# A change to a kernel

A Trainium2 kernel in raw Bass. Each change is traced through the code before it is run; then its result is given, and at the end why.

## The inputs

From the reference program:

~~~python
kernel_name = 'mk_prb_d2_jaxref_r8_4e878e'
~~~

The reference program's inputs, by name, type and shape:

~~~text
L0_attn_x: float32 [16, 512, 128]
L0_attn_W_DQ: float32 [64, 8]
L0_attn_W_UQ: float32 [8, 64]
L0_attn_W_DKV: float32 [128, 8]
L0_attn_W_UKV: float32 [16, 128]
L0_attn_W_QR: float32 [64, 8]
L0_attn_W_KR: float32 [64, 8]
L0_attn_W_O: float32 [8, 8]
L0_attn_q_norm_w: float32 [8]
L0_attn_k_norm_w: float32 [8]
L0_ffn_W_r: float32 [128, 128]
L0_ffn_W_k: float32 [128, 128]
L0_ffn_W_v: float32 [128, 128]
L0_ffn_mu_r: float32 [128]
L0_ffn_mu_k: float32 [128]
L1_attn_w_qkv: float32 [128, 384]
L1_attn_w_proj: float32 [128, 128]
L1_attn_b_proj: float32 [128]
L1_ffn_fc1_A: float32 [32, 128, 64]
L1_ffn_fc1_B: float32 [32, 64, 512]
L1_ffn_fc2_A: float32 [32, 512, 64]
L1_ffn_fc2_B: float32 [32, 64, 128]
L1_ffn_fc1_logits: float32 [32]
L1_ffn_fc2_logits: float32 [32]
~~~

## The kernel

This version passes the check below. Parts that the changes do not touch are left out, as marked.

~~~python
import collections
import math
from contextlib import ExitStack
from itertools import zip_longest
import numpy as np
import concourse.bass as bass
from concourse import mybir
F32 = mybir.dt.float32
BF16 = mybir.dt.bfloat16
I32 = mybir.dt.int32
U16 = mybir.dt.uint16
ALU = mybir.AluOpType
ACT = mybir.ActivationFunctionType
AX_X = mybir.AxisListType.X
P = 128
NB, T, D = 16, 512, 128
H, HD = 16, 8
NT = T // P
G = 4
NG = H // G
FF = 512
NF = FF // P
PRIM, RANK = 32, 64
NC = PRIM * RANK // P
VW, PAIR = 32, 2
NPAIR = NG // PAIR
ACC = VW // PAIR
SCALE = float(HD) ** -0.5
LN_EPS = 1e-5
RMS_EPS = 1.1920929e-07
NEG = -1e30
TWO_MINUS_ONES = -(1.0 + 0xBF80 / 2.0 ** 23)
PHI = (1.0 + math.sqrt(5.0)) / 2.0
GELU_C, GELU_K = 0.7978845608028654, 0.044715
Q_PARTS = (0, 0, 1, 0, 1, 2)
K_PARTS = (0, 1, 0, 2, 1, 0)
TERMS = len(Q_PARTS)
BROW = 48
BIAS_ROWS = 4 * 3
MROW = BROW + BIAS_ROWS
KROWS = MROW + 2
E, HALF = 2, P // 2
STACK_DMAS = 2 * E * TERMS
MROW_DMAS = 2
FIRST, LAST = -2, NB
COMPOSE_FROM = 24
BOTH = 3
ST_BANKS, MAX_BANKS = 3, 4
PACKS = {
    0: (((0, 0),), ((2, 0), (2, 2)), ((0, 1),), ((1, 0), (3, 0)), ((0, 2),), ((1, 1), (3, 1)), ((0, 3),),
        ((2, 1), (2, 3)), ((1, 2), (3, 2)), ((1, 3), (3, 3))),
    1: tuple(((kt, j),) for kt in range(NT) for j in (1, 0, 3, 2)),
}
TILES = [[(p, pack, tile) for p, pack in enumerate(PACKS[layer]) for tile in pack] for layer in range(2)]
PACK_ROWS = len(PACKS[0])
EXPS = [len(PACKS[layer]) for layer in range(2)]
def beside_tiles(layer):
    seen, order = collections.Counter(), []
    for _, _, (kt, j) in TILES[layer]:
        e, qt = 1 - j % E, NT - 1 - kt
        order.append((e + E * seen[e, qt], qt))
        seen[e, qt] += 1
    return order
BESIDE = [beside_tiles(layer) for layer in range(2)]
def max_blocks(i):
    _, pack, tile = TILES[0][i]
    qt = BESIDE[0][i][1]
    if qt == 1:
        column, diagonal = 2 * P * pack.index(tile), (P, 3 * P)
    elif qt == NT - 1:
        column, diagonal = 0, (3 * P,)
    else:
        column, diagonal = (0 if qt == 2 else 3 * P), (2 * P, 3 * P)
    return column, (diagonal if tile == pack[-1] else None)
def max_column(j, qt):
    return 2 * NT * (j % E) + NT * (j // E) + qt
def place(layer, kt, j):
    if layer == 1:
        return G * kt + j, 0, T
    width = T - P * kt
    row, column = {0: (j, 0), 1: (G + j, 0), 3: (G + j, T - P), 2: (2 * G + j % 2, 2 * P * (j // 2))}[kt]
    return row, column, width
WORK_USES = {
    0: {"MT0": (2, 0, 0), "FR": (6, 0, 1), "FK": (9, 0, 1), "XT": (14, 0, 2), "FV": (15, 0, 1),
        "OA": (16, 0, -1), "MT1": (19, 0, 0), "PJ0": (22, 0, 2), "PJ1": (24, 0, 2), "PJ2": (27, 0, 2),
        "PJ3": (31, 0, 2), "MT2": (32, 0, 0), "FT": (35, 0, 1), "QT": (47, 1, 2), "OB": (49, 0, 0),
        "MT3": (54, 0, 1), "KT": (59, 1, 2)},
    1: {"H0": (3, 0, 1), "MT0": (4, 0, 0), "H1": (9, 0, 1), "H2": (15, 0, 1), "MT1": (17, 0, 0),
        "OA": (19, 0, -1), "XT": (21, 0, 2), "AT": (25, 0, -1), "H3": (28, 0, 1), "PR": (30, 0, -1),
        "VP": (33, 0, 1), "MT2": (35, 0, 0), "QT": (42, 1, 2), "KT": (44, 2, 2), "OB": (48, 0, 0),
        "Y0": (53, 0, 1), "Y1": (57, 0, 1), "MT3": (59, 0, 1), "Y2": (61, 0, 1), "Y3": (62, 0, 1)},
}
BY_DVE = ("OA", "OB", "FV", "QT", "KT", "PR")
OTHER_WORK = {
    0: {"MIX": (2, 1), "LN": (3, 2), "NORM": (7, 2), "VALUES": (15, 1), "POST": (21, -1),
        "STORE": (26, -1), "SQUARE": (32, 2), "MEAN": (35, 2), "ROOT": (38, 2), "SCALE_QK": (43, 2)},
    1: {"LN": (3, 2), "NORM": (18, 2), "BESIDE": (22, -1), "STORE": (34, -1)},
}
def bf16_parts(x):
    parts, left = [], np.asarray(x, np.float64)
    for _ in range(3):
        bits = left.astype(np.float32).view(np.uint32)
        bits = ((bits + 0x7FFF + ((bits >> 16) & 1)) >> 16).astype(np.uint32)
        parts.append(bits.astype(np.uint16))
        left = left - (bits << 16).view(np.float32).astype(np.float64)
    return parts
# ... lines 107 to 113 left out
    def sign_bits(x):
        return np.where(x > 0, 0x3F80, np.where(x < 0, 0xBF80, 0)).astype(np.uint16)
# ... lines 116 to 125 left out
    def __init__(self, layer, number, i=None):
        self.layer, self.number, self.i = layer, number, i
    def has(self, off):
        return 0 <= self.number + off < NB
    def parity(self, off):
        return (self.number + off) % 2
    def due(self, name, slot):
        at = {**WORK_USES[self.layer], **OTHER_WORK[self.layer]}[name]
        return at[0] == slot and self.has(at[-1])
    def out(self, name, slot, more=0):
        at, later, off = WORK_USES[self.layer][name]
        return at + later + more == slot and self.has(off)
    def after(self, name, slot, later):
        at, off = OTHER_WORK[self.layer][name]
        return at + later == slot and self.has(off)
    def count(self, per, extra=0, off=0):
        fixed = per * (self.number + off) + extra
        return fixed if self.i is None else self.i * (2 * per) + fixed
    def packs(self, layer, u, number, off=0):
        return EXPS[layer] * (NG * (self.number + off) + u) + number
    def use(self, key):
        return USES[self.layer, self.number, key]
Use = collections.namedtuple("Use", "ring bank before full taken")
def slots_in_order():
    for n in range(FIRST, LAST + 1 - BOTH):
        yield from ((Body(0, n), slot) for slot in range(NG * NT * G))
    for n in range(BOTH):
        for slot in range(NG * NT * G):
            yield Body(0, LAST + 1 - BOTH + n), slot
            yield Body(1, FIRST + n), slot
    for n in range(FIRST + BOTH, LAST + 1):
        yield from ((Body(1, n), slot) for slot in range(NG * NT * G))
# ... lines 158 to 160 left out
    def add(key, ring, layer, semaphore, full=None):
        counts[layer, semaphore] += 1
        at = len(rings[ring])
        before = rings[ring][at - banks[ring]] if at >= banks[ring] else None
        taken = (layer, semaphore, counts[layer, semaphore])
        rings[ring].append(taken)
        uses[key] = Use(ring, at % banks[ring], before, full, taken[1:])
    for body, slot in slots_in_order():
        layer, u, i = body.layer, slot // (NT * G), slot % (NT * G)
# ... lines 170 to 182 left out
USES = ring_uses()
def run(body):
    for _ in body:
        pass
def run_first_layer(eng, body):
    for n in range(FIRST + 2, LAST + 1 - BOTH):
        run(body(Body(0, n)))
def run_both_layers(body):
    for n in range(BOTH):
        for _ in zip_longest(body(Body(0, LAST + 1 - BOTH + n)), body(Body(1, FIRST + n))):
            pass
def run_second_layer(eng, body):
    for n in range(FIRST + BOTH, LAST + 1):
        run(body(Body(1, n)))
def wait(eng, sem, value):
    if not isinstance(value, int) or value > 0:
        eng.wait_ge(sem, value)
def wait_apart(eng, sem, value, passed):
    if not isinstance(value, int):
        eng.wait_ge(sem, value)
        eng.sem_inc(passed, 1)
    elif value > 0:
        eng.wait_ge(sem, value)
def build(nc, a, out):
    x_in = a["L0_attn_x"]
    x1_dram = nc.dram_tensor("x1_between_layers", (NB, T, D), F32).ap()
    parts_dram = nc.dram_tensor("parts_scratch", (2, 3, P, T), BF16).ap()
    x_src = {0: x_in, 1: x1_dram}
    x_dst = {0: x1_dram.rearrange("b t d -> (b t) d"), 1: out.rearrange("b t d -> (b t) d")}
# ... lines 212 to 217 left out
    with ExitStack() as ctx:
        def sb(name, shape, dt=F32):
            return ctx.enter_context(nc.sbuf_tensor(name, shape, dt))
        def sem(name):
            return ctx.enter_context(nc.semaphore(name))
        s1 = ctx.enter_context(nc.psum_tensor("scores_for_max", [P, MAX_BANKS, T], F32))
        st = ctx.enter_context(nc.psum_tensor("scores_transposed", [P, ST_BANKS, T], F32))
        acc = ctx.enter_context(nc.psum_tensor("pv_acc", [P, T], F32))
# ... lines 226 to 234 left out
        x_tile = sb("x_tile", [P, NT, D])
        xn = sb("xn", [P, NT, D])
        x_res = sb("x_res", [P, NT, D])
        x_new = sb("x_new", [P, NT, D])
# ... lines 239 to 241 left out
        ffn = sb("ffn", [P, 2, NT, D])
        rest = sb("rest", [P, 2, T])
        fa = sb("fa", [P, T])
        fb = sb("fb", [P, T])
        fc = sb("fc", [P, T])
        fd = sb("fd", [P, T])
        stats = sb("stats", [P, NT, 6])
        mv = sb("mv", [P, NT, 2])
        rstd = sb("rstd", [P, NT])
        sqr = sb("sqr", [P, NT, 2 * P])
        ssq = sb("ssq", [P, NT * 32])
        rrms = sb("rrms", [P, NT * 32])
        maxs = sb("maxs", [P, 2, G * NT])
        msp = sb("msp", [P, 2, G * NT], BF16)
        mT = sb("mT", [2 * G * NT, P], BF16)
        rsum = sb("rsum", [P, NT * G * PAIR])
        half = sb("minus_half", [P, NT * 32])
        ident = sb("ident", [P, P])
# ... lines 260 to 263 left out
        blocks = sb("blocks", [P, P])
        near_bias = sb("near_bias", [P, NT, P])
        slots_now = sb("slots_now", [P, 2, NT], I32)
        a_batch = sb("a_batch", [P, NT], I32)
        wcat = sb("wcat", [P, 4, P])
        wrkv = sb("wrkv", [P, 3, P])
        mu = sb("mu", [P, 4])
        normw = sb("normw", [P, 2, HD])
        wqkv = sb("wqkv", [P, 3 * P])
        wproj = sb("wproj", [P, P])
        bproj = sb("bproj", [P, P])
        w1 = sb("w1", [P, FF])
        w2 = sb("w2", [P, NF, D])
# ... lines 277 to 291 left out
        rep_chain = sem("rep_chain")
        passed = sem("passed")
        ready = sem("ready")
        S = []
        for layer in range(2):
# ... lines 297 to 307 left out
        ENGINES = 5
        SETUP_LOADS, LATER_LOADS = 18, 10
        def border(eng, n):
            eng.drain().then_inc(ready, 1)
            eng.wait_ge(ready, ENGINES * n)
# ... lines 313 to 316 left out
        def load_for_compose(eng, n):
            stage, name = compose_loads[n]
            eng.dma_start(stage.rearrange("p (c n) -> p c n", c=NC),
                          a[name].rearrange("(c p) n -> p c n", p=P)).then_inc(compose_in[n], 16)
# ... lines 321 to 360 left out
                def load_bias(side, p):
                    for e in range(E):
                        row = HALF * e + BROW
                        sp.dma_start((qs, ks)[side][p][row:row + BIAS_ROWS, :, :].bitcast(U16),
                                     bias_dram[side].unsqueeze(1).broadcast_to([BIAS_ROWS, H // E, T])
                                     ).then_inc(bias_in, 16)
                def load_x(of, batch):
                    if of == 1:
                        sp.wait_ge(S[0]["xn_done"], NT * NB)
                        sp.wait_ge(S[0]["x_stored"], 16 * NT * (batch + 1))
                    wait(sp, S[of]["xn_done"], NT * batch)
                    sp.dma_start(x_tile[:], x_src[of][batch].rearrange("(t p) f -> p t f", p=P)
                                 ).then_inc(S[of]["x_loaded"], 16)
# ... lines 374 to 429 left out
        def _(pe):
# ... lines 431 to 442 left out
            def compose_first(slot):
                c = (slot - COMPOSE_FROM) // 2
                if slot < COMPOSE_FROM or slot % 2 or c >= NC:
                    return
                if c == 0:
                    pe.wait_ge(setup_dve, 6)
                    pe.wait_ge(compose_in[1], 16)
                last = mm(acc[:], stage_a1[:, P * c:P * c + P], stage_b1[:, FF * c:FF * c + FF],
                          start=(c == 0), stop=(c == NC - 1))
                if c == NC - 1:
                    last.then_inc(setup_pe, 1)
            def compose_second(slot):
                f, c = slot // NC, slot % NC
                if slot == 0:
                    pe.wait_ge(setup_dve, 7)
                    pe.wait_ge(stage_free, 1)
                    pe.wait_ge(compose_in[2], 16)
                last = mm(acc[:, P * f:P * f + P], stage_a2[:, FF * c + P * f:FF * c + P * f + P],
                          stage_b2[:, P * c:P * c + P], start=(c == 0), stop=(c == NC - 1))
                if slot == NF * NC - 1:
                    last.then_inc(setup_pe, 1)
            def body(B):
                s, layer = S[B.layer], B.layer
                def claim(key):
                    use = B.use(key) if isinstance(key, str) else key
                    if use.before:
                        layer_, semaphore, count = use.before
                        pe.wait_ge(S[layer_][semaphore], count)
                    return (st, s1)[use.ring][:, use.bank, :]
                def taken_out(name):
                    pe.wait_ge(s[B.use(name).taken[0]], B.use(name).taken[1])
# ... lines 474 to 542 left out
                def other(slot):
                    u, full = slot // 16, s["work_full"]
                    mo, mu_ = (u + 1) // NG, (u + 1) % NG
                    for name, oo, pair in (("OA", -1, 1), ("OB", 0, 0)):
                        if B.due(name, slot):
                            work = claim(name)
                            pe.wait_ge(s["acc_taken"], B.count(NPAIR, pair + 1, oo))
                            for qt in range(NT):
                                last = tr(work[:, P * qt:P * qt + P], accS[:, P * qt:P * qt + P], ident[:])
                            last.then_inc(full, 1)
                    if B.due(f"MT{u}", slot):
                        work = claim(f"MT{u}")
                        pe.wait_ge(s["msplit"], B.count(2 * NG, 2 * mu_ + 2, mo))
                        tr(work[0:2 * G * NT, 0:P // 2].bitcast(BF16), msp[:].rearrange("p a b -> p (a b)"),
                           identb[:]).then_inc(full, 1)
                    if B.due("XT", slot):
                        work = claim("XT")
                        pe.wait_ge(s["xn_done"], B.count(NT, NT, 2))
                        for t in range(NT):
                            last = tr(work[:, P * t:P * t + P], xn[:, t, :], ident[:])
                        last.then_inc(full, 1)
                    if layer == 0:
                        for n, name in enumerate(("FR", "FK")):
                            if B.due(name, slot):
                                work = claim(name)
                                pe.wait_ge(s["mix_done"], B.count(4, 2 * n + 2, 1))
                                mm(work, wrkv[:, n, :], (fa, fb)[n][:], start=True, stop=True).then_inc(full, 1)
                        if B.due("FV", slot):
                            work = claim("FV")
                            pe.wait_ge(s["kact_done"], B.count(1, 1, 1))
                            mm(work, wrkv[:, 2, :], fd[:], start=True, stop=True).then_inc(full, 1)
                        for t in range(NT):
                            if B.due(f"PJ{t}", slot):
                                work = claim(f"PJ{t}")
                                if t == 0:
                                    taken_out("XT")
                                mm(work, xnT[:, B.parity(2), 1 + P * t:1 + P * t + P],
                                   wcat[:].rearrange("p a n -> p (a n)"), start=True, stop=True).then_inc(full, 1)
                        if B.due("FT", slot):
                            work = claim("FT")
                            taken_out("FV")
                            for t in range(NT):
                                last = tr(work[:, P * t:P * t + P], fa[:, P * t:P * t + P], ident[:])
                            last.then_inc(full, 1)
                        for side, name in enumerate(("QT", "KT")):
                            if B.due(name, slot):
                                work = claim(name)
                                if side == 0:
                                    pe.wait_ge(s["rms"], B.count(4, 4, 2))
                                else:
                                    pe.wait_ge(s["k_done"], B.count(2, 2, 2))
                                for t in range(NT):
                                    last = tr(work[:, P * t:P * t + P], big[:, t, P * side:P * side + P], ident[:])
                                last.then_inc(full, 1)
                    else:
                        for f in range(NF):
                            if B.due(f"H{f}", slot):
                                work = claim(f"H{f}")
                                mm(work, w1[:, P * f:P * f + P], xnT[:, B.parity(1), 1:T + 1],
                                   start=True, stop=True).then_inc(full, 1)
                        if B.due("AT", slot):
                            work = claim("AT")
# ... lines 605 to 663 left out
        def _(act):
# ... lines 665 to 671 left out
            def body(B):
                s, layer = S[B.layer], B.layer
                full, taken = s["work_full"], s["act_taken"]
                def filled(name):
                    act.wait_ge(full, B.use(name).full)
                    return (st, s1)[B.use(name).ring][:, B.use(name).bank, :]
                def other(slot):
                    u = slot // 16
                    mo, mu_ = (u + 1) // NG, (u + 1) % NG
                    if B.out(f"MT{u}", slot):
                        work = filled(f"MT{u}")
                        if layer == 1 and B.number == FIRST + 1:
                            act.wait_ge(S[0]["mrow_loaded"], NG * 16 * MROW_DMAS * NB)
                        wait(act, s["mrow_loaded"], B.count(NG * 16 * MROW_DMAS, 16 * MROW_DMAS * mu_, mo))
                        fn(mT[:], work[0:2 * G * NT, 0:P // 2].bitcast(BF16), ACT.Copy).then_inc(taken, 1)
                    if B.out("XT", slot):
                        work = filled("XT")
                        fn(xnT[:, B.parity(2), 1:T + 1], work, ACT.Copy).then_inc(taken, 1)
                    for side, name in enumerate(("QT", "KT")):
                        if B.due(name, slot):
                            first_part(side)
                        if B.out(name, slot, 1):
                            second_part(side)
                    if layer == 0:
                        if B.out("FR", slot):
                            work = filled("FR")
                            fn(fc[:], work, ACT.Tanh, scale=0.5).then_inc(taken, 1)
                        if B.out("FK", slot):
                            work = filled("FK")
                            fn(fd[:], work, ACT.Relu).then_inc(taken, 1)
                        for t in range(NT):
                            if B.out(f"PJ{t}", slot):
                                work = filled(f"PJ{t}")
                                if t == 0:
                                    wait(act, s["vals_done"], B.count(1, 0, 2))
                                fn(big[:, t, :], work, ACT.Copy).then_inc(taken, 1)
                        if B.due("VALUES", slot):
                            wait(act, s["pv_done"], B.count(NG * NT, 0))
                            fn(vals[:, B.parity(1), :, :, 0:HD],
                               big[:, :, 3 * P:4 * P].rearrange("p t (h d) -> p t h d", h=H), ACT.Copy
                               ).then_inc(s["vals_done"], 1)
                        if B.out("FT", slot):
                            work = filled("FT")
                            if B.has(-1):
                                act.wait_ge(s["post"], B.count(2, 2, -1))
                            fn(ffn[:, B.parity(1)].rearrange("p t d -> p (t d)"), work, ACT.Copy, scale=0.5
                               ).then_inc(taken, 1)
                        if B.due("SQUARE", slot):
                            act.wait_ge(taken, B.use("PJ3").taken[1])
                            fn(sqr[:], big[:, :, 0:2 * P], ACT.Square).then_inc(s["sq_done"], 1)
                        if B.due("ROOT", slot):
                            act.wait_ge(s["rms"], B.count(4, 3, 2))
                            fn(rrms[:], ssq[:], ACT.Sqrt).then_inc(s["root_done"], 1)
                    else:
                        for f in range(NF):
                            if B.out(f"H{f}", slot):
                                work = filled(f"H{f}")
                                wait(act, s["hidden_done"], B.count(NF, f, 1))
                                fn(fd[:], work, ACT.Copy)
                                fn(fa[:], work, ACT.Square, scale=GELU_K ** 0.5).then_inc(taken, 1)
                            if B.out(f"H{f}", slot, 3):
                                act.wait_ge(s["gelu"], B.count(NF, f + 1, 1))
                                fn(fc[:], fb[:], ACT.Tanh, scale=GELU_C).then_inc(s["tanh_done"], 1)
                        if B.out("AT", slot):
                            work = filled("AT")
                            fn(attT[:], work, ACT.Copy).then_inc(taken, 1)
                        if B.out("VP", slot):
                            work = filled("VP")
# ... lines 740 to 752 left out
                def first_part(side):
                    work = filled(("QT", "KT")[side])
                    if layer == 1 and B.number == FIRST:
                        act.wait_ge(S[0]["parts_stored"], 32 * NB)
                    wait(act, s["parts_stored"], B.count(32, 0, 2))
                    fn(parts[:, side, 0, :], work, ACT.Copy).then_inc(s["part0_done"], 1)
                def second_part(side):
                    act.wait_ge(s["dve_taken"], B.use(("QT", "KT")[side]).taken[1])
                    fn(parts[:, side, 1, :], rest[:, side], ACT.Copy).then_inc(s["part1_done"], 1)
# ... lines 762 to 796 left out
        def _(dve):
            v = nc.vector
            def weigh(l):
                dve.wait_ge(compose_in[3 * l], 16)
                rows = (stage_a1, stage_b2)[l].rearrange("p (c n) -> p c n", c=NC)
                v.tensor_tensor(rows, rows, lcol[:, l, :].unsqueeze(2).broadcast_to([P, NC, P]),
                                ALU.mult).then_inc(setup_dve, 1)
            def set_up():
# ... lines 805 to 826 left out
                for l in range(2):
                    for two, rows in enumerate((slice(0, 64), slice(64, P))):
                        own = lall[rows, l, :].rearrange("p (c two) -> p two c", two=2)[:, two, :]
                        last = v.tensor_scalar(lcol[rows, l, :], own, lst[rows, l, 3:4], None, ALU.mult)
                last.then_inc(rep_chain, 1)
                dve.wait_ge(rep_chain, 3)
                dve.wait_ge(setup_pe, 2)
                v.tensor_tensor(wcat[:], s1[:, 0, :].rearrange("p (a n) -> p a n", a=4),
                                blocks[:].unsqueeze(1).broadcast_to([P, 4, P]), ALU.mult)
                v.tensor_tensor(normw[:, 1, :], normw[:, 0, :], normw[:, 1, :], ALU.mult).then_inc(rep_chain, 1)
                dve.wait_ge(rep_chain, 4)
                other_map = wcat[:, 2, :].rearrange("p (h d) -> p h d", h=H)
                v.tensor_tensor(other_map, other_map, normw[:, 0, :].unsqueeze(1).broadcast_to([P, H, HD]), ALU.mult)
                v.memset(xnT[:, :, 0:1], 0.0).then_inc(setup_dve, 1)
                weigh(0)
            def before_second_body():
                weigh(1)
                dve.wait_ge(setup_pe, 3)
                v.tensor_copy(w1[:], acc[:]).then_inc(stage_free, 1)
                dve.wait_ge(later_in, 16 * LATER_LOADS)
                v.tensor_scalar(mu[:, 2:4], mu[:, 0:2], -1.0, 1.0, ALU.mult, ALU.add).then_inc(rep_chain, 1)
                dve.wait_ge(rep_chain, 5)
            def after_second_body():
                dve.wait_ge(setup_pe, 4)
                v.tensor_scalar(w2[:].rearrange("p f d -> p (f d)"), acc[:], 0.5, None, ALU.mult
                                ).then_inc(stage_free, 1)
                v.memset(vals[:, 1], 0.0).then_inc(rep_chain, 1)
                dve.wait_ge(rep_chain, 6)
                v.memset(vals[:, 1, :, :, HD:HD + 1].rearrange("p t h d -> p (t h) d"), 1.0
                         ).then_inc(stage_free, 1)
            def body(B):
                s, layer = S[B.layer], B.layer
                full, taken = s["work_full"], s["dve_taken"]
                def filled(name):
                    dve.wait_ge(full, B.use(name).full)
                    return (st, s1)[B.use(name).ring][:, B.use(name).bank, :]
                def link(op, name, per, n, off):
                    op.then_inc(s[name], 1)
                    dve.wait_ge(s[name], B.count(per, n, off))
                def other(slot):
                    u = slot // 16
                    for name, oo, pair in (("OA", -1, 1), ("OB", 0, 0)):
                        if B.out(name, slot):
                            work = filled(name)
                            heads = work.rearrange("p (x c) -> p x c", c=ACC)
                            if B.has(-1):
                                before = Body(layer, B.number - 1).use("OB") if name == "OA" else B.use("OA")
                                dve.wait_ge(taken, before.taken[1])
                            link(v.reciprocal(rsum[:], heads[:, :, HD]), "rec", NPAIR, pair + 1, oo)
                            if pair == 0 and layer == 0 and B.has(oo - 1):
                                dve.wait_ge(s["post"], B.count(2, 2, oo - 1))
                            if pair == 0 and layer == 1 and B.number + oo == 0:
                                dve.wait_ge(S[0]["post"], 2 * NB)
                            for n in range(PAIR):
                                first = G * HD * (PAIR * pair + n)
                                last = v.tensor_tensor(
# ... lines 883 to 885 left out
                                    .unsqueeze(3).broadcast_to([P, NT, G, HD]), ALU.mult)
                            last.then_inc(taken, 1)
                    if B.due("LN", slot):
                        dve.wait_ge(s["x_loaded"], B.count(16, 16, 2))
                        for t in range(NT):
                            last = v.bn_stats(stats[:, t, :], x_tile[:, t, :])
                        last.then_inc(s["ln"], 1)
                        wait_apart(dve, s["ln"], B.count(3, 1, 2), passed)
                        for t in range(NT):
                            last = v.bn_aggr(mv[:, t, :], stats[:, t, :])
                        link(last, "ln", 3, 2, 2)
                        v.tensor_scalar(mv[:, :, 1], mv[:, :, 1], LN_EPS, None, ALU.add).then_inc(s["ln"], 1)
                    if B.due("NORM", slot):
                        dve.wait_ge(s["pow_ln"], B.count(1, 1, 2))
                        for t in range(NT):
                            v.tensor_scalar(xn[:, t, :], x_tile[:, t, :], mv[:, t, 0:1], rstd[:, t:t + 1],
                                            ALU.subtract, ALU.mult).then_inc(s["xn_done"], 1)
                    for side, name in enumerate(("QT", "KT")):
                        if B.out(name, slot):
                            leave_rest(side)
                    if layer == 0:
                        if B.due("MIX", slot):
                            xt = xnT[:, B.parity(1), :]
                            for n, mix in enumerate((fa, fb)):
                                link(v.tensor_scalar(mix[:], xt[:, 1:T + 1], mu[:, n:n + 1], None, ALU.mult),
                                     "mix_done", 4, 2 * n + 1, 1)
                                v.scalar_tensor_tensor(out=mix[:], in0=xt[:, 0:T], scalar=mu[:, 2 + n:3 + n],
                                                       in1=mix[:], op0=ALU.mult, op1=ALU.add
                                                       ).then_inc(s["mix_done"], 1)
                        if B.out("FV", slot):
                            work = filled("FV")
                            v.scalar_tensor_tensor(out=fa[:], in0=fc[:], scalar=1.0, in1=work,
                                                   op0=ALU.add, op1=ALU.mult).then_inc(taken, 1)
                        if B.due("MEAN", slot):
                            dve.wait_ge(s["sq_done"], B.count(1, 1, 2))
                            link(v.reduce_sum(ssq[:].rearrange("p (t x) -> p t x", t=NT),
                                              sqr[:].rearrange("p t (x d) -> p t x d", d=HD), AX_X),
                                 "rms", 4, 1, 2)
# ... lines 924 to 946 left out
                def leave_rest(side):
                    work = filled(("QT", "KT")[side])
                    if layer == 1 and B.number == FIRST:
                        dve.wait_ge(S[0]["part2_done"], 2 * NB)
                    dve.wait_ge(s["part0_done"], B.count(2, side + 1, 2))
                    v.tensor_tensor(rest[:, side], work, parts[:, side, 0, :], ALU.subtract).then_inc(taken, 1)
                def gelu_inner(f):
                    dve.wait_ge(s["act_taken"], B.use(f"H{f}").taken[1])
                    v.scalar_tensor_tensor(out=fb[:], in0=fa[:], scalar=1.0, in1=fd[:], op0=ALU.add,
                                           op1=ALU.mult).then_inc(s["gelu"], 1)
                def gelu_outer(f):
                    dve.wait_ge(s["tanh_done"], B.count(NF, f + 1, 1))
                    if f == 0 and B.number == FIRST + 1:
                        dve.wait_ge(S[0]["vals_done"], NB)
                    v.scalar_tensor_tensor(out=big[:, f, :], in0=fc[:], scalar=1.0, in1=fd[:],
                                           op0=ALU.add, op1=ALU.mult).then_inc(s["hidden_done"], 1)
                def reduce_tiles(of, su, m):
                    bank, column = of.use(("max", su, m)).bank, max_column(*BESIDE[1][m])
                    if m % 2 == 0 and of.use(("max", su, m + 1)).bank == bank + 1:
                        return
                    dve.wait_ge(s["s1_ready"], of.packs(1, su, m + 1))
                    if m % 2 == 1 and of.use(("max", su, m - 1)).bank == bank - 1:
                        column = max_column(*BESIDE[1][m - 1])
                        v.reduce_max(maxs[:, su % 2, :].rearrange("p (e x) -> p e x", e=E)[:, :, column],
                                     s1[:, bank - 1:bank + 1, :], AX_X).then_inc(s["red_done"], 2)
                    else:
                        v.reduce_max(maxs[:, su % 2, column:column + 1], s1[:, bank, :], AX_X
                                     ).then_inc(s["red_done"], 1)
# ... lines 975 to 1016 left out
        def _(pool):
# ... lines 1018 to 1021 left out
            def clear_first_buffers():
                g.memset(vals[:, 0], 0.0).then_inc(setup_pool, 1)
                g.memset(stacks[:, :, 0, :].bitcast(F32), 0.0).then_inc(setup_pool, 1)
                g.memset(stacks[:, :, 1, :].bitcast(F32), TWO_MINUS_ONES).then_inc(setup_pool, 1)
                pool.wait_ge(setup_pool, 4)
                g.memset(vals[:, 0, :, :, HD:HD + 1].rearrange("p t h d -> p (t h) d"), 1.0).then_inc(setup_pool, 1)
                pool.wait_ge(setup_pool, 5)
            def body(B):
                s, layer = S[B.layer], B.layer
                def third_part(side):
                    pool.wait_ge(s["part1_done"], B.count(2, side + 1, 2))
                    g.tensor_tensor(parts[:, side, 2, :], rest[:, side], parts[:, side, 1, :],
                                    ALU.subtract).then_inc(s["part2_done"], 1)
                def store():
                    first = B.i is None and B.number == 1
                    if not first:
                        wait(pool, s["x_stored"], B.count(16 * NT, 0, -1))
                        g.tensor_tensor(slots_now[:, layer, :], slots_now[:, layer, :], a_batch[:], ALU.add
                                        ).then_inc(s["slots_moved"], 1)
                        wait_apart(pool, s["slots_moved"], B.count(1, 0, -1), passed)
                    if layer == 0:
                        pool.wait_ge(s["post"], B.count(2, 2, -1))
                    else:
                        pool.wait_ge(s["dve_taken"], B.use("PR").taken[1])
                    for t in range(NT):
                        g.indirect_dma_start(x_dst[layer],
                                             bass.IndirectOffsetOnAxis(slots_now[:, layer, t:t + 1], 0),
                                             x_new[:, t, :], None).then_inc(s["x_stored"], 16)
                def other(slot):
                    if B.due("STORE", slot):
                        store()
                    if B.after("LN", slot, 1):
                        pool.wait_ge(s["ln"], B.count(3, 3, 2))
                        g.tensor_tensor(rstd[:], mv[:, :, 1], half[:, 0:NT], ALU.pow).then_inc(s["pow_ln"], 1)
                    if layer == 0:
                        if B.out("FK", slot, 1):
                            pool.wait_ge(s["act_taken"], B.use("FK").taken[1])
                            g.tensor_tensor(fd[:], fd[:], fd[:], ALU.mult).then_inc(s["kact_done"], 1)
                        if B.due("POST", slot):
                            pool.wait_ge(s["dve_taken"], B.use("OA").taken[1])
                            pool.wait_ge(s["res_loaded"], B.count(16, 16, -1))
                            wait(pool, s["x_stored"], B.count(16 * NT, 0, -1))
                            g.tensor_tensor(x_new[:], x_res[:], att[:], ALU.add).then_inc(s["post"], 1)
                            pool.wait_ge(s["post"], B.count(2, 1, -1))
                            g.tensor_tensor(x_new[:], x_new[:], ffn[:, B.parity(-1)], ALU.add
                                            ).then_inc(s["post"], 1)
                        if B.after("SCALE_QK", slot, 1):
                            pool.wait_ge(s["rms"], B.count(4, 4, 2))
                            k = big[:, :, P:2 * P]
                            kh = k.rearrange("p t (h d) -> p t h d", h=H)
                            g.tensor_tensor(kh, kh, normw[:, 1, :].unsqueeze(1).unsqueeze(1)
                                            .broadcast_to([P, NT, H, HD]), ALU.mult).then_inc(s["k_done"], 1)
                            pool.wait_ge(s["k_done"], B.count(2, 1, 2))
                            g.tensor_tensor(k, k, big[:, :, 2 * P:3 * P], ALU.add).then_inc(s["k_done"], 1)
                    else:
                        if B.due("BESIDE", slot):
                            pool.wait_ge(s["res_loaded"], B.count(16, 16, -1))
                            g.tensor_tensor(x_res[:], x_res[:], ffn[:, B.parity(-1)], ALU.add
                                            ).then_inc(s["beside_done"], 1)
                            pool.wait_ge(s["beside_done"], B.count(2, 1, -1))
                            g.tensor_tensor(x_res[:], x_res[:], bproj[:].unsqueeze(1).broadcast_to([P, NT, D]),
                                            ALU.add).then_inc(s["beside_done"], 1)
                    for side, name in enumerate(("QT", "KT")):
                        if B.out(name, slot, 2):
                            third_part(side)
                def mask(off, u, kt):
                    exps = max(n for n, pack in enumerate(PACKS[0]) if (kt, G - 1) in pack) + 1
                    wait_apart(pool, s["exp_done"], B.count(NG * EXPS[0], EXPS[0] * u + exps, off), passed)
                    row, column, width = place(0, kt, 0)
                    row += PACK_ROWS * (u % 2)
                    if kt == 2:
                        diag = probs[:, row:row + G // 2, :].rearrange("p a (b n) -> p (a b) n", n=width)[:, :, 0:P]
                    else:
                        diag = probs[:, row:row + G, column:column + P]
                    g.affine_select(out=diag, in_=diag, compare_op=ALU.is_ge, fill=0.0, base=0,
                                    pattern=[[0, G], [1, P]], channel_multiplier=-1).then_inc(s["masked"], 1)
                def split_max(u):
                    mo, mu_ = (u + 1) // NG, (u + 1) % NG
                    if B.has(mo):
                        m = maxs[:, mu_ % 2, :]
                        pool.wait_ge(s["red_done"], B.packs(layer, mu_ + 1, 0, mo))
                        g.tensor_copy(msp[:, 0, :], m).then_inc(s["msplit"], 1)
                        pool.wait_ge(s["msplit"], B.count(2 * NG, 2 * mu_ + 1, mo))
                        g.tensor_tensor(msp[:, 1, :], m, msp[:, 0, :], ALU.subtract).then_inc(s["msplit"], 1)
# ... lines 1106 to 1132 left out
def kernel(**inputs):
# ... lines 1134 to 1161 left out
    for name, value in send.items():
        value = _np.ascontiguousarray(value)
        arrays[f"in_{name}_dram"] = value
        args[name] = nc.dram_tensor(f"in_{name}_dram", value.shape, _mybir.dt.from_np(value.dtype),
                                    kind="ExternalInput").ap()
    out = nc.dram_tensor("out_0_dram", (NB, T, D), _mybir.dt.float32, kind="ExternalOutput").ap()
# ... lines 1168 to 1171 left out
~~~

## The check

Each version is built for the chip and then run in the instruction-level simulator with its race detector on. The run must end, and the outputs must be finite and agree with the reference within bounds. A version can fail by a data race, a semaphore race, a deadlock, NaN or inf, wrong values, a read of memory that it has not written, or a refusal by the build. The simulator fills memory that was never written with NaN and refuses most reads of bytes that still belong to an earlier tile.

## Change 1, to the kernel above

~~~diff
--- before.py
+++ after.py
@@ -45,6 +45,7 @@
 FIRST, LAST = -2, NB
 COMPOSE_FROM = 24
 BOTH = 3
+STORE_STEPS = 2
 ST_BANKS, MAX_BANKS = 3, 4
 PACKS = {
     0: (((0, 0),), ((2, 0), (2, 2)), ((0, 1),), ((1, 0), (3, 0)), ((0, 2),), ((1, 1), (3, 1)), ((0, 3),),
@@ -81,20 +82,20 @@
     row, column = {0: (j, 0), 1: (G + j, 0), 3: (G + j, T - P), 2: (2 * G + j % 2, 2 * P * (j // 2))}[kt]
     return row, column, width
 WORK_USES = {
-    0: {"MT0": (2, 0, 0), "FR": (6, 0, 1), "FK": (9, 0, 1), "XT": (14, 0, 2), "FV": (15, 0, 1),
-        "OA": (16, 0, -1), "MT1": (19, 0, 0), "PJ0": (22, 0, 2), "PJ1": (24, 0, 2), "PJ2": (27, 0, 2),
-        "PJ3": (31, 0, 2), "MT2": (32, 0, 0), "FT": (35, 0, 1), "QT": (47, 1, 2), "OB": (49, 0, 0),
-        "MT3": (54, 0, 1), "KT": (59, 1, 2)},
-    1: {"H0": (3, 0, 1), "MT0": (4, 0, 0), "H1": (9, 0, 1), "H2": (15, 0, 1), "MT1": (17, 0, 0),
-        "OA": (19, 0, -1), "XT": (21, 0, 2), "AT": (25, 0, -1), "H3": (28, 0, 1), "PR": (30, 0, -1),
-        "VP": (33, 0, 1), "MT2": (35, 0, 0), "QT": (42, 1, 2), "KT": (44, 2, 2), "OB": (48, 0, 0),
+    0: {"MT0": (2, 0, 0), "FR": (6, 0, 1), "FK": (9, 0, 1), "XT": (14, 0, 2), "OA": (16, 1, -1),
+        "MT1": (21, 0, 0), "PJ0": (22, 0, 2), "PJ1": (24, 0, 2), "PJ2": (27, 0, 2), "PJ3": (31, 0, 2),
+        "MT2": (32, 0, 0), "FV": (35, 0, 1), "QT": (47, 1, 2), "OB": (49, 0, 0), "MT3": (54, 0, 1),
+        "KT": (59, 1, 2)},
+    1: {"H0": (3, 0, 1), "MT0": (6, 0, 0), "H1": (9, 0, 1), "H2": (15, 0, 1), "MT1": (17, 0, 0),
+        "OA": (19, 0, -1), "XT": (20, 0, 2), "AT": (25, 0, -1), "H3": (28, 0, 1), "PR": (30, 0, -1),
+        "VP": (33, 0, 1), "QT": (42, 1, 2), "MT2": (43, 0, 0), "KT": (44, 2, 2), "OB": (48, 0, 0),
         "Y0": (53, 0, 1), "Y1": (57, 0, 1), "MT3": (59, 0, 1), "Y2": (61, 0, 1), "Y3": (62, 0, 1)},
 }
 BY_DVE = ("OA", "OB", "FV", "QT", "KT", "PR")
 OTHER_WORK = {
-    0: {"MIX": (2, 1), "LN": (3, 2), "NORM": (7, 2), "VALUES": (15, 1), "POST": (21, -1),
+    0: {"MIX": (2, 1), "LN": (3, 2), "NORM": (11, 2), "VALUES": (15, 1), "POST": (21, -1),
         "STORE": (26, -1), "SQUARE": (32, 2), "MEAN": (35, 2), "ROOT": (38, 2), "SCALE_QK": (43, 2)},
-    1: {"LN": (3, 2), "NORM": (18, 2), "BESIDE": (22, -1), "STORE": (34, -1)},
+    1: {"LN": (3, 2), "NORM": (19, 2), "BESIDE": (22, -1), "STORE": (34, -1)},
 }
 def bf16_parts(x):
     parts, left = [], np.asarray(x, np.float64)
@@ -248,6 +249,7 @@
         stats = sb("stats", [P, NT, 6])
         mv = sb("mv", [P, NT, 2])
         rstd = sb("rstd", [P, NT])
+        shift = sb("minus_mean_rstd", [P, NT])
         sqr = sb("sqr", [P, NT, 2 * P])
         ssq = sb("ssq", [P, NT * 32])
         rrms = sb("rrms", [P, NT * 32])
@@ -267,7 +269,7 @@
         a_batch = sb("a_batch", [P, NT], I32)
         wcat = sb("wcat", [P, 4, P])
         wrkv = sb("wrkv", [P, 3, P])
-        mu = sb("mu", [P, 4])
+        mu = sb("mu", [P, 2])
         normw = sb("normw", [P, 2, HD])
         wqkv = sb("wqkv", [P, 3 * P])
         wproj = sb("wproj", [P, P])
@@ -562,15 +564,24 @@
                             last = tr(work[:, P * t:P * t + P], xn[:, t, :], ident[:])
                         last.then_inc(full, 1)
                     if layer == 0:
-                        for n, name in enumerate(("FR", "FK")):
-                            if B.due(name, slot):
-                                work = claim(name)
-                                pe.wait_ge(s["mix_done"], B.count(4, 2 * n + 2, 1))
-                                mm(work, wrkv[:, n, :], (fa, fb)[n][:], start=True, stop=True).then_inc(full, 1)
+                        if B.due("FR", slot):
+                            work = claim("FR")
+                            pe.wait_ge(s["mix_done"], B.count(3, 2, 1))
+                            for t in range(NT):
+                                last = mm(work[:, P * t:P * t + P], fa[:, P * t:P * t + P], wrkv[:, 0, :],
+                                          start=True, stop=True)
+                            last.then_inc(full, 1)
+                        if B.due("FK", slot):
+                            work = claim("FK")
+                            pe.wait_ge(s["mix_done"], B.count(3, 3, 1))
+                            mm(work, wrkv[:, 1, :], fb[:], start=True, stop=True).then_inc(full, 1)
                         if B.due("FV", slot):
                             work = claim("FV")
                             pe.wait_ge(s["kact_done"], B.count(1, 1, 1))
-                            mm(work, wrkv[:, 2, :], fd[:], start=True, stop=True).then_inc(full, 1)
+                            for t in range(NT):
+                                last = mm(work[:, P * t:P * t + P], fd[:, P * t:P * t + P], wrkv[:, 2, :],
+                                          start=True, stop=True)
+                            last.then_inc(full, 1)
                         for t in range(NT):
                             if B.due(f"PJ{t}", slot):
                                 work = claim(f"PJ{t}")
@@ -578,12 +589,6 @@
                                     taken_out("XT")
                                 mm(work, xnT[:, B.parity(2), 1 + P * t:1 + P * t + P],
                                    wcat[:].rearrange("p a n -> p (a n)"), start=True, stop=True).then_inc(full, 1)
-                        if B.due("FT", slot):
-                            work = claim("FT")
-                            taken_out("FV")
-                            for t in range(NT):
-                                last = tr(work[:, P * t:P * t + P], fa[:, P * t:P * t + P], ident[:])
-                            last.then_inc(full, 1)
                         for side, name in enumerate(("QT", "KT")):
                             if B.due(name, slot):
                                 work = claim(name)
@@ -684,6 +689,11 @@
                             act.wait_ge(S[0]["mrow_loaded"], NG * 16 * MROW_DMAS * NB)
                         wait(act, s["mrow_loaded"], B.count(NG * 16 * MROW_DMAS, 16 * MROW_DMAS * mu_, mo))
                         fn(mT[:], work[0:2 * G * NT, 0:P // 2].bitcast(BF16), ACT.Copy).then_inc(taken, 1)
+                    if B.due("NORM", slot):
+                        act.wait_ge(s["pow_ln"], B.count(2, 2, 2))
+                        for t in range(NT):
+                            fn(xn[:, t, :], x_tile[:, t, :], ACT.Identity, scale=rstd[:, t:t + 1],
+                               bias=shift[:, t:t + 1]).then_inc(s["xn_done"], 1)
                     if B.out("XT", slot):
                         work = filled("XT")
                         fn(xnT[:, B.parity(2), 1:T + 1], work, ACT.Copy).then_inc(taken, 1)
@@ -710,12 +720,6 @@
                             fn(vals[:, B.parity(1), :, :, 0:HD],
                                big[:, :, 3 * P:4 * P].rearrange("p t (h d) -> p t h d", h=H), ACT.Copy
                                ).then_inc(s["vals_done"], 1)
-                        if B.out("FT", slot):
-                            work = filled("FT")
-                            if B.has(-1):
-                                act.wait_ge(s["post"], B.count(2, 2, -1))
-                            fn(ffn[:, B.parity(1)].rearrange("p t d -> p (t d)"), work, ACT.Copy, scale=0.5
-                               ).then_inc(taken, 1)
                         if B.due("SQUARE", slot):
                             act.wait_ge(taken, B.use("PJ3").taken[1])
                             fn(sqr[:], big[:, :, 0:2 * P], ACT.Square).then_inc(s["sq_done"], 1)
@@ -844,14 +848,13 @@
                 dve.wait_ge(setup_pe, 3)
                 v.tensor_copy(w1[:], acc[:]).then_inc(stage_free, 1)
                 dve.wait_ge(later_in, 16 * LATER_LOADS)
-                v.tensor_scalar(mu[:, 2:4], mu[:, 0:2], -1.0, 1.0, ALU.mult, ALU.add).then_inc(rep_chain, 1)
-                dve.wait_ge(rep_chain, 5)
+                v.tensor_scalar(wrkv[:, 2, :], wrkv[:, 2, :], 0.5, None, ALU.mult)
             def after_second_body():
                 dve.wait_ge(setup_pe, 4)
                 v.tensor_scalar(w2[:].rearrange("p f d -> p (f d)"), acc[:], 0.5, None, ALU.mult
                                 ).then_inc(stage_free, 1)
                 v.memset(vals[:, 1], 0.0).then_inc(rep_chain, 1)
-                dve.wait_ge(rep_chain, 6)
+                dve.wait_ge(rep_chain, 5)
                 v.memset(vals[:, 1, :, :, HD:HD + 1].rearrange("p t h d -> p (t h) d"), 1.0
                          ).then_inc(stage_free, 1)
             def body(B):
@@ -894,27 +897,23 @@
                         for t in range(NT):
                             last = v.bn_aggr(mv[:, t, :], stats[:, t, :])
                         link(last, "ln", 3, 2, 2)
+                        v.tensor_scalar(mv[:, :, 0], mv[:, :, 0], -1.0, None, ALU.mult)
                         v.tensor_scalar(mv[:, :, 1], mv[:, :, 1], LN_EPS, None, ALU.add).then_inc(s["ln"], 1)
-                    if B.due("NORM", slot):
-                        dve.wait_ge(s["pow_ln"], B.count(1, 1, 2))
-                        for t in range(NT):
-                            v.tensor_scalar(xn[:, t, :], x_tile[:, t, :], mv[:, t, 0:1], rstd[:, t:t + 1],
-                                            ALU.subtract, ALU.mult).then_inc(s["xn_done"], 1)
                     for side, name in enumerate(("QT", "KT")):
                         if B.out(name, slot):
                             leave_rest(side)
                     if layer == 0:
                         if B.due("MIX", slot):
                             xt = xnT[:, B.parity(1), :]
+                            link(v.tensor_tensor(fd[:], xt[:, 1:T + 1], xt[:, 0:T], ALU.subtract), "mix_done", 3, 1, 1)
                             for n, mix in enumerate((fa, fb)):
-                                link(v.tensor_scalar(mix[:], xt[:, 1:T + 1], mu[:, n:n + 1], None, ALU.mult),
-                                     "mix_done", 4, 2 * n + 1, 1)
-                                v.scalar_tensor_tensor(out=mix[:], in0=xt[:, 0:T], scalar=mu[:, 2 + n:3 + n],
-                                                       in1=mix[:], op0=ALU.mult, op1=ALU.add
-                                                       ).then_inc(s["mix_done"], 1)
+                                v.scalar_tensor_tensor(out=mix[:], in0=fd[:], scalar=mu[:, n:n + 1], in1=xt[:, 0:T],
+                                                       op0=ALU.mult, op1=ALU.add).then_inc(s["mix_done"], 1)
                         if B.out("FV", slot):
                             work = filled("FV")
-                            v.scalar_tensor_tensor(out=fa[:], in0=fc[:], scalar=1.0, in1=work,
+                            if B.has(-1):
+                                dve.wait_ge(s["post"], B.count(2, 2, -1))
+                            v.scalar_tensor_tensor(out=ffn[:, B.parity(1)].rearrange("p t d -> p (t d)"), in0=fc[:], scalar=1.0, in1=work,
                                                    op0=ALU.add, op1=ALU.mult).then_inc(taken, 1)
                         if B.due("MEAN", slot):
                             dve.wait_ge(s["sq_done"], B.count(1, 1, 2))
@@ -1043,16 +1042,20 @@
                         pool.wait_ge(s["post"], B.count(2, 2, -1))
                     else:
                         pool.wait_ge(s["dve_taken"], B.use("PR").taken[1])
-                    for t in range(NT):
-                        g.indirect_dma_start(x_dst[layer],
-                                             bass.IndirectOffsetOnAxis(slots_now[:, layer, t:t + 1], 0),
-                                             x_new[:, t, :], None).then_inc(s["x_stored"], 16)
+                def store_rows(t):
+                    g.indirect_dma_start(x_dst[layer], bass.IndirectOffsetOnAxis(slots_now[:, layer, t:t + 1], 0),
+                                         x_new[:, t, :], None).then_inc(s["x_stored"], 16)
                 def other(slot):
                     if B.due("STORE", slot):
                         store()
+                    for t in range(NT):
+                        if B.after("STORE", slot, STORE_STEPS * t):
+                            store_rows(t)
                     if B.after("LN", slot, 1):
                         pool.wait_ge(s["ln"], B.count(3, 3, 2))
                         g.tensor_tensor(rstd[:], mv[:, :, 1], half[:, 0:NT], ALU.pow).then_inc(s["pow_ln"], 1)
+                        pool.wait_ge(s["pow_ln"], B.count(2, 1, 2))
+                        g.tensor_tensor(shift[:], mv[:, :, 0], rstd[:], ALU.mult).then_inc(s["pow_ln"], 1)
                     if layer == 0:
                         if B.out("FK", slot, 1):
                             pool.wait_ge(s["act_taken"], B.use("FK").taken[1])
~~~

### Trace

1. Hunks in order.
- `STORE_STEPS = 2` is added.
- Slot tables. Layer 0: OA becomes (16,1), MT1 21, FV 35, FT is gone, NORM 11. Layer 1: MT0 6, XT 20, MT2 43, NORM 19.
- New tile `shift` [P, NT]; `mu` shrinks to [P, 2].
- PE: FR and FV become four matmuls each, with swapped operands. FK waits mix_done 3. FT is removed.
- ACT: NORM arrives (x_tile to xn, increments xn_done). The FT copy to `ffn` goes.
- DVE setup: `wrkv[:, 2, :]` is halved in place; rep_chain 6 becomes 5.
- DVE body: mean negated, NORM removed, MIX uses `fd`, FV writes `ffn`.
- Pool: stores spread over slots; a second pow_ln step writes `shift`.

2. Do the evacuation counts still match claim order? `taken` is numbered in `add` order. Layer 0 DVE claims OA16, FV35, QT47, OB49, KT59 and evacuates at 17, 35, 48, 49, 60: same order. Layer 1 DVE evacuates OA19, PR30, QT43, KT46, OB48: same order. ACT evacuates in its claim slot throughout, including MT2 at 43. No two works of one layer share a slot. The middle of `ring_uses` is left out, so exact banks cannot be formed; `claim` takes its waits from that table.

3. Could the paired layer 1 reduction hang after the shift in banks? It defers tile m only if m+1 lies one bank higher. That would hang if the uses were five apart. With at most one max tile and one work per layer per slot, at most three uses fall between, so the difference is at most four. This rests on partly unseen placement; nothing printed makes a hang.

4. MT2 moves from 35 to 43 in layer 1. The next unit starts at slot 48, leaving 5 slots, as MT3 at 59 leaves before 64. Is `msp` overwritten by Pool before MT2 reads it? `split_max` waits `red_done` for all packs of the next unit. Those come from PE tiles, the late ones issued after slot 43 if one tile goes per slot. The issuing code `scores_max` is left out. MT0 at 6 and MT1 at 21 have more room.

5. LN. `link(last, "ln", 3, 2, 2)` completes bn_aggr before the negation reads `mv`. The negation has no increment, but the following tensor_scalar has the third `ln` increment, and VectorE is strict FIFO by the Trainium skill (PSUM page). Pool waits ln 3, writes rstd, waits pow_ln `count(2, 1, 2)`, writes shift, increments again. For batch 0 the values are 1 and 2; for batch 15, 31 and 32. The self-wait also covers the warning that Pool cores are not mutually ordered.

6. NORM on ACT waits pow_ln 2, so rstd and shift are written. x*rstd + (-mean*rstd) equals (x-mean)*rstd. Scale and bias are [P,1] SBUF operands, which ACTIVATE takes; Identity is a cheap function in every set, per the Trainium skill's ScalarE page. The definition of `fn` is left out.

7. Are mv, rstd, shift and x_tile overwritten early? The next LN waits x_loaded; that load waits `xn_done >= NT * batch`; ACT increments xn_done only after pow_ln 2. So the chain closes for all four. Layer 1's first load also waits `xn_done, NT * NB`.

8. Is `xn` overwritten while PE transposes the former batch? ACT itself waited for XT's `full` in the previous body before `fn(xnT...)`. Its NORM comes later in the same stream, with engine-attached completion from PE. Across layers, layer 0's last XT is at number 13, and layer 1's first NORM is beside number 14. Closed.

9. At slot 20 of layer 1, PE needs xn_done from ACT slot 19. ACT NORM needs Pool slot 4 and DVE slot 3 only. In `other`, NORM precedes XT. No cycle.

10. MIX: fd = x - x_prev, then fd*mu + x_prev = mu*x + (1-mu)*x_prev, as before. mix_done per batch: link 1, then 2 and 3. PE waits 2 for fa, 3 for fb. For number -1 these are 1, 2, 3; for number 14, 46, 47, 48.

11. `fd` is newly written at slot 2. Its last reader is PE FV in the previous body; DVE waited that `full` at slot 35. Relu then overwrites fd after FK's `full`, hence after mix_done 3, when both DVE reads are over. fc: Tanh waits FR `full`, after mix_done, which follows DVE's former FV read. In the joint phase layer 0's last MIX and FV are at number 14, beside layer 1 number -2, which has no H. H0 at number -1 waits PE's `full`, after FV; its tanh into fc waits `gelu`, which follows DVE's FV. Closed.

12. FR: fa[:, tokens].T @ wrkv0 gives [token, dout]; four 128-column blocks fill one 512-column bank. Each has start=True: only bits are cleared, no block accumulates later, so data stay. FV: relu² fd is [feature, token], since FK keeps its form, giving [token, dout]. Both operands of `(fc + 1) * work` agree in layout, and match ffn's [P, t, d]. The 0.5 of FT moved into wrkv2. One PSUM input on DVE is legal.

13. Is halved wrkv2 ready? DVE waits later_in, halves it, and PE FV needs kact_done, hence FK, hence mix_done from later DVE instructions in the same FIFO. No DVE instruction reads it, so the missing self-wait does no harm. rep_chain reached 4 in set_up; the vals memset now makes 5, matching the new wait. `mu[:, 2:4]` has no printed reader left.

14. `ffn`: batch n+1 uses batch n-1's buffer. DVE waits post `count(2, 2, -1)` when it exists; POST is at slot 21, before 35. Its reader POST waits dve_taken of OA, which follows the FV write two bodies earlier in DVE order. Closed both ways.

15. Does the wait on post in DVE make a cycle? POST needs OA (DVE slot 17), res_loaded and older x_stored; all precede slot 35. None.

16. Stores go at 26, 28, 30, 32 and 34, 36, 38, 40. `store()` runs before t=0 and holds the waits for slots and data. The next POST waits `x_stored` for all four, and so does the next slots_now update. Layer 0's last store, number 16, is beside layer 1 number 0, which has no store. Closed. The layer 1 x_new write is left out.

17. xnT: ACT overwrites the parity buffer after MIX reads it; ACT's FK `full` implies mix_done 3. Closed. The alias of stage tiles with fd cannot be seen, but compose_second spans the whole second body, in which fd was already written before.

18. No fault was found. The riskiest new access is MIX writing `fd`, closed by `work = filled("FV")` in the former body; next is ACT's NORM, closed by the pow_ln wait. Remaining risk lies in bank placement and the msp order, both partly unseen. Forecast: it passes.

Verdict before the run: it passes the check (chance of passing: 80 in 100).

### Result

The version passed the check. It also gave the right result on a Trainium2 chip.

## Why change 1 passed

A near version deadlocked:

~~~text
DeadlockException: Deadlock detected!
simulate(): machine quiescent with 12 timeline(s) still parked — deadlock:
  Core 0: DVE waits for PL, PL waits for DVE.
  Core 0: DVE is stuck at I-21509 (TensorScalarPtr, kernel.py:913): post_0 (Sem147) is 0 and must be >= 2. PL I-26048 (TensorTensor, kernel.py:1060) would add 1, but comes 1 instruction after I-26047, where PL is stuck; 31 more instructions would add to it.
  Core 0: PL is stuck at I-26047 (EventSemaphore, just before kernel.py:1060): dve_taken_0 (Sem123) is 9 and must be >= 11. DVE I-21509 (TensorScalarPtr, kernel.py:913) would add 1, but DVE is stuck at it; 70 more instructions would add to it.
[cut]
~~~

From that version to this one (the hunks that bear on the fault; 5 others are left out):

~~~diff
--- before.py
+++ after.py
@@ -82,18 +83,18 @@
     return row, column, width
 WORK_USES = {
-    0: {"MT0": (2, 0, 0), "FR": (6, 0, 1), "FK": (9, 0, 1), "XT": (14, 0, 2), "FV": (15, 0, 1),
-        "OA": (16, 0, -1), "MT1": (19, 0, 0), "PJ0": (22, 0, 2), "PJ1": (24, 0, 2), "PJ2": (27, 0, 2),
-        "PJ3": (31, 0, 2), "MT2": (32, 0, 0), "QT": (47, 1, 2), "OB": (49, 0, 0),
-        "MT3": (54, 0, 1), "KT": (59, 1, 2)},
-    1: {"H0": (3, 0, 1), "MT0": (4, 0, 0), "H1": (9, 0, 1), "H2": (15, 0, 1), "MT1": (17, 0, 0),
-        "OA": (19, 0, -1), "XT": (21, 0, 2), "AT": (25, 0, -1), "H3": (28, 0, 1), "PR": (30, 0, -1),
-        "VP": (33, 0, 1), "MT2": (35, 0, 0), "QT": (42, 1, 2), "KT": (44, 2, 2), "OB": (48, 0, 0),
+    0: {"MT0": (2, 0, 0), "FR": (6, 0, 1), "FK": (9, 0, 1), "XT": (14, 0, 2), "OA": (16, 1, -1),
+        "MT1": (21, 0, 0), "PJ0": (22, 0, 2), "PJ1": (24, 0, 2), "PJ2": (27, 0, 2), "PJ3": (31, 0, 2),
+        "MT2": (32, 0, 0), "FV": (35, 0, 1), "QT": (47, 1, 2), "OB": (49, 0, 0), "MT3": (54, 0, 1),
+        "KT": (59, 1, 2)},
+    1: {"H0": (3, 0, 1), "MT0": (6, 0, 0), "H1": (9, 0, 1), "H2": (15, 0, 1), "MT1": (17, 0, 0),
+        "OA": (19, 0, -1), "XT": (20, 0, 2), "AT": (25, 0, -1), "H3": (28, 0, 1), "PR": (30, 0, -1),
+        "VP": (33, 0, 1), "QT": (42, 1, 2), "MT2": (43, 0, 0), "KT": (44, 2, 2), "OB": (48, 0, 0),
         "Y0": (53, 0, 1), "Y1": (57, 0, 1), "MT3": (59, 0, 1), "Y2": (61, 0, 1), "Y3": (62, 0, 1)},
 }
 BY_DVE = ("OA", "OB", "FV", "QT", "KT", "PR")
 OTHER_WORK = {
-    0: {"MIX": (2, 1), "LN": (3, 2), "NORM": (7, 2), "VALUES": (15, 1), "POST": (21, -1),
+    0: {"MIX": (2, 1), "LN": (3, 2), "NORM": (11, 2), "VALUES": (15, 1), "POST": (21, -1),
         "STORE": (26, -1), "SQUARE": (32, 2), "MEAN": (35, 2), "ROOT": (38, 2), "SCALE_QK": (43, 2)},
-    1: {"LN": (3, 2), "NORM": (18, 2), "BESIDE": (22, -1), "STORE": (34, -1)},
+    1: {"LN": (3, 2), "NORM": (19, 2), "BESIDE": (22, -1), "STORE": (34, -1)},
 }
 def bf16_parts(x):
~~~

The likeliest break is the new wait in front of the `ffn` write: at FV, DVE holds for `s["post"], B.count(2, 2, -1)`, while POST on Pool first waits `B.use("OA").taken[1]`, which DVE itself must increment. DVE issues in order, so OA's evacuation must precede FV's in the body. The table keeps it so: `"OA": (16, 1, -1)` is evacuated at slot 17, POST is at 21, `"FV": (35, 0, 1)` at 35.

The near version had the same wait with `"FV": (15, 0, 1)` and `"OA": (16, 0, -1)`. Body 1 is the first with `B.has(-1)`, and its FV needs post 2. The message shows DVE stuck there with post 0, and Pool stuck before its `x_new` add. Layer 0's `dve_taken` increments recount as 2 in body -2 (QT, KT), 3 in body -1 and 4 in body 0, which makes 9. Body 1's FV would be the tenth and OA the eleventh, exactly "is 9 and must be >= 11".

In the older passing kernel this wait stood on ACT before the FT copy at slot 35, so DVE could reach OA. The deciding rule, one in-order stream per engine, is from the Trainium skill; the cycle is named by the message. The passing version also ran correctly on a chip.

The trace in hindsight. The forecast was right. Step 15 decided it: POST "needs OA (DVE slot 17), res_loaded and older x_stored; all precede slot 35". That is the ordering the near version lacked, and step 14 rightly placed POST at 21 before FV at 35. Step 3 on banks rested on `ring_uses`, step 4 on `scores_max`, step 6 on `fn`, step 16 on the layer 1 `x_new` write and step 17 on the stage aliases, all left out. The pass settles these doubts for this build in the simulator; on the chip it shows only a right result in the run made.

To carry over. When a wait moves to another engine along with its write, check that everything the awaited instruction needs from that engine is issued earlier in that engine's own stream. Test it at the first body in which the wait is active.
